# A change to a kernel

A Trainium2 kernel in raw Bass. Each change is traced through the code before it is run; then its result is given, and at the end why.

## The inputs

From the reference program:

~~~python
kernel_name = 'mk_adaln_d2_jaxref_r8_8c1278'
~~~

The reference program's inputs, by name, type and shape:

~~~text
L0_attn_x: float32 [8, 256, 128]
L0_attn_W_dkv: float32 [128, 32]
L0_attn_W_uk: float32 [32, 512]
L0_attn_W_uv: float32 [32, 512]
L0_attn_W_dq: float32 [128, 64]
L0_attn_W_uq: float32 [64, 512]
L0_attn_W_qr: float32 [64, 256]
L0_attn_W_kr: float32 [128, 32]
L0_attn_W_out: float32 [512, 128]
L0_attn_idx_wq: float32 [128, 256]
L0_attn_idx_wk: float32 [128, 64]
L0_attn_idx_w: float32 [4]
L0_attn_raw_delta: float32 [16]
L0_ffn_wqkv: float32 [2, 128, 1536]
L0_ffn_q_scale: float32 [2, 64]
L0_ffn_k_scale: float32 [2, 64]
L0_ffn_wo: float32 [2, 512, 128]
L0_ffn_ln_g: float32 [2, 128]
L0_ffn_ln_b: float32 [2, 128]
L0_ffn_w1: float32 [2, 128, 682]
L0_ffn_b1: float32 [2, 682]
L0_ffn_w2: float32 [2, 341, 128]
L0_ffn_b2: float32 [2, 128]
L0_c: float32 [8, 128]
L0_wmod: float32 [128, 768]
L1_attn_W_qkv: float32 [384, 128]
L1_attn_b_qkv: float32 [384]
L1_attn_W_out: float32 [128, 128]
L1_attn_b_out: float32 [128]
L1_ffn_gate_w: float32 [16, 128]
L1_ffn_expert_bias: float32 [16]
L1_ffn_w_gate: float32 [16, 128, 128]
L1_ffn_w_up: float32 [16, 128, 128]
L1_ffn_w_down: float32 [16, 128, 128]
L1_ffn_shared_gate_w: float32 [128, 128]
L1_ffn_shared_up_w: float32 [128, 128]
L1_ffn_shared_down_w: float32 [128, 128]
L1_c: float32 [8, 128]
L1_wmod: float32 [128, 768]
~~~

## The kernel

This version passes the check below. Parts that the changes do not touch are left out, as marked.

~~~python
import math
from contextlib import ExitStack
import numpy as np
import concourse.bass as bass
from concourse import mybir
F32 = mybir.dt.float32
BF16 = mybir.dt.bfloat16
U32 = mybir.dt.uint32
ALU = mybir.AluOpType
ACT = mybir.ActivationFunctionType
AX = mybir.AxisListType
P = 128
B, L, D = 8, 256, 128
NB = 2
PASSES = B // NB
NT = NB * L // P
W = NB * L
H, DH, DR, DC, DQ = 8, 64, 32, 32, 64
IH = 4
LW, RANKS = 64, 32
GT = L - LW
GP = 4
NG = GT // GP
GF = DC + 2 * DR
WIN = 64
HID = 341
SETUP = ("weights_loaded", "cols_set", "setup_exp", "c_act_ready", "delta_ready", "delta_sin", "mod_mm", "absorb_mm",
         "setup_done", "dve_setup_step", "act_setup_step")
HC = [128, 128, 85]
E1, TOPK = 16, 8
H1, D1 = 16, 8
WMAX = 192
EXCLUDED, FORWARD, TAKEN = -3.0e38, -1.0e30, -3.4e38
MASKED = -1.0e30
SCALE_A = float(DH + DR) ** -0.5
SCALE_1 = 1.0 / math.sqrt(D1)
ROUTE = 2.826
LN_AND_EXP = "natural_log_exp_and_others"
LN_SHIFT = 65536.0
def shape_constants():
# ... lines 41 to 49 left out
    rank = np.arange(LW, LW + RANKS).astype(f)[None, :] * np.tile(theta, 2)[:, None]
# ... lines 51 to 83 left out
    def __init__(self, eng, sem):
        self.eng, self.sem, self.n = eng, sem, 0
    def mark(self, ins):
        ins.then_inc(self.sem, 1)
        self.n += 1
        return self.n
    def wait(self, n=None):
        self.eng.wait_ge(self.sem, self.n if n is None else n)
    def link(self, ins):
        self.mark(ins)
        self.wait()
def program(nc, A, out, idx_scratch, score_scratch):
    ctx = ExitStack()
    with ctx:
        def sb(name, shape, dt=F32):
            return ctx.enter_context(nc.sbuf_tensor(name, shape, dt))
        done = ctx.enter_context(nc.semaphore("pass_done"))
        go = {n: ctx.enter_context(nc.semaphore("go_" + n)) for n in ("sp", "act", "dve", "pe")}
        sems = {}
        def sig(name):
            if name not in sems:
                sems[name] = ctx.enter_context(nc.semaphore(name))
            return sems[name]
        SAf = sb("SAf", [P, 4096])
        loads = []
        def weight(name, shape, src=None):
            t = sb("w_" + name, shape)
            loads.append((t[tuple(slice(None) for _ in shape)], A[name] if src is None else src))
            return t
        ident = weight("ident", [P, P])
# ... lines 114 to 118 left out
        source = weight("source", [P, 2])
# ... lines 120 to 125 left out
        idx_w = sb("idx_w", [P, IH])
# ... lines 127 to 154 left out
        big = sb("big", [P, 2048])
# ... lines 156 to 178 left out
        ropeC = sb("ropeC", [P, 6, DR])
        ropeS = sb("ropeS", [P, 6, DR])
# ... lines 181 to 199 left out
        ka = sb("ka", [P, NT, 2, DC + DR])
        kaT = sb("kaT", [P, W])
        kv_part = [sb(n, [P, NT, GF], BF16) for n in ("kv_hi", "kv_mid", "kv_lo")]
        kv_rem = SAf[:, 0:2 * NT * GF].rearrange("p (s k n) -> p s k n", s=2, k=NT)
        xc, sq, rstd = big[:, 0:W], big[:, W:2 * W], big[:, 2 * W:3 * W]
        irel = big[:, 0:2 * IH * WMAX].rearrange("p (s h n) -> p s h n", s=2, h=IH)
        qa = sb("qa", [P, H, DC + DR])
        qb = sb("qb", [P, H, GF])
        queries = sb("queries", [P, 4 * W + NB * GT * H])
        qaT = queries[:, 0:4 * W].rearrange("p (i n) -> p i n", i=4)
        qbT = queries[0:GF, 4 * W:].rearrange("p (b t h) -> p b t h", b=NB, h=H)
# ... lines 211 to 213 left out
        topi = sb("topi", [P, NT, RANKS], U32)
        topb = sb("topb", [P, NT, RANKS], BF16)
        kto = sb("kto", [P, 4096])
        q_abs, q_mu, q_c, q_s = (kto[:, 256 * i:256 * i + 256] for i in range(4))
        hot0 = kto[:, 0:3072].bitcast(BF16)
        oTa = kto[:, 3072:4096].rearrange("p (i n) -> p i n", i=2)
        kT = kto[:, 0:2048].rearrange("p (i n) -> p i n", i=4)
# ... lines 221 to 223 left out
        hot1 = big[:, 0:LW * RANKS // 2].bitcast(BF16)
        wide = sb("wide", [P, GT * RANKS])
        gath = wide[0:GF, :]
        idxb = wide[:, 3072:6144].bitcast(BF16)
        og = wide[0:DC, 0:GT * H].rearrange("p (t h) -> p t h", h=H)
        qiT = wide[:, 0:1024].rearrange("p (i n) -> p i n", i=2)
        kiT = wide[:, 1024:1536]
# ... lines 231 to 236 left out
        PT = sb("PT", [P, 4, 512])
# ... lines 238 to 247 left out
        ps = ctx.enter_context(nc.psum_tensor("ps", [P, 8, 512], F32))
        def pass_end(eng, name):
            eng.drain().then_inc(done, 1)
            eng.wait_ge(go[name], 1)
            eng.sem_clear(go[name])
        def cols(k):
            return slice(P * k, P * k + P)
        def bcols(b):
            return slice(L * b, L * b + L)
        def keys(T):
            return P if T == 0 else WMAX
        def key_cols(b, T):
            return slice(L * b, L * b + P) if T == 0 else slice(L * b + LW, L * b + L)
        def SA(T, width):
            return SAf[:, 2048 * T:2048 * T + H * width].rearrange("p (h n) -> p h n", h=H)
        def bc(ap, axis, n):
            v = ap.unsqueeze(axis)
            shape = list(v.shape)
            shape[axis] = n
            return v.broadcast_to(shape)
        ls1, rl1 = (t[:, 0:8, :].rearrange("p u h -> p (u h)") for t in (ls, rl))
        def probs1(u):
            return SAf[:, 1024 * (u % 4):1024 * (u % 4) + 1024].rearrange("p (e n) -> p e n", e=4)
        def turned_copy1(eng, u, which, done_):
            z = 2 * u + which
            eng.wait_ge(sig("l1_turned"), z + 1)
            if u >= 2:
                eng.wait_ge(sig("l1_pv"), u - 1)
            if which == 0:
                ins = eng.activation(PT[:, z % 4, :], ps[:, 4 + z % 3, :], ACT.Copy)
            else:
                ins = eng.tensor_copy(PT[:, z % 4, :], ps[:, 4 + z % 3, :])
            ins.then_inc(sig(done_), 1)
        SCORE_BANKS = {0: [(0, (0, 2, 4, 6)), (1, (1, 3, 5, 7))],
# ... lines 282 to 284 left out
        UNITS = {0: [(0, 0), (4, 0)], 1: [(0, 0), (0, 1), (4, 0), (4, 1)]}
        UNITS_BEFORE = [0, 2, 6, 8]
        block = ctx.enter_context(nc.Block())
        @block.sync
        def _(sp):
            for dst, src in loads:
                sp.dma_start(dst, src).then_inc(sig("weights_loaded"), 16)
            for dst, src in rows:
                n = dst.shape[-1] if len(dst.shape) == 2 else dst.shape[1] * dst.shape[2]
                flat = dst[:, :] if len(dst.shape) == 2 else dst[:, :, :].rearrange("p a n -> p (a n)")
                sp.dma_start(flat, src.to_broadcast([P, n])).then_inc(sig("weights_loaded"), 16)
            with sp.Fori(0, PASSES) as it:
                src = A["x"][bass.ds(NB * it, NB), :, :].rearrange("b (t p) d -> p (b t) d", p=P)
                sp.dma_start(x_tok[:, :, :], src).then_inc(sig("x_loaded"), 16)
                for b in range(NB):
                    sp.wait_ge(sig("top_ready"), 2 * b + 2)
                    first = LW * RANKS
                    sp.dma_start(idx_scratch[b, 0:first].rearrange("(p r) -> p r", r=RANKS),
                                 topb[LW:P, 2 * b, :]).then_inc(sig("idx_saved"), 16)
                    sp.dma_start(idx_scratch[b, first:].rearrange("(p r) -> p r", r=RANKS),
                                 topb[:, 2 * b + 1, :]).then_inc(sig("idx_saved"), 16)
                def spread(b):
                    sp.wait_ge(sig("idx_saved"), 32 * NB)
                    if b > 0:
                        sp.wait_ge(sig("gscore_mm"), 3 * b)
                        sp.wait_ge(sig("gathT_mm"), 3 * b)
                    sp.dma_start(idxb, idx_scratch[b:b + 1, :].to_broadcast([P, GT * RANKS]))\
                      .then_inc(sig("idx_spread"), 16)
                spread(0)
                for b in range(NB):
                    for n in range(3):
                        sp.wait_ge(sig("gsc_ready"), 3 * b + n + 1)
                        to = score_scratch[b, n, :].rearrange("(m q c) -> q m c", q=4, c=512)
                        sp.dma_start(to, gsc[:, n, :]).then_inc(sig("gsc_saved"), 16)
                    if b + 1 < NB:
                        spread(b + 1)
                    for n in range(3):
                        sp.wait_ge(sig("gsc_saved"), 48 * (b + 1))
                        T, p0 = (0, LW) if n == 0 else (1, LW * (n - 1))
                        if n == 0 and b > 0:
                            sp.wait_ge(sig("pt_mm"), 6 * b)
                            sp.wait_ge(sig("xg_loaded"), 192 * b)
                        dst = SA(T, keys(T) + RANKS)
                        for t in range(GP):
                            own = score_scratch[b, n, :].rearrange("(t h g u r) -> t u g h r", t=GP, h=H, g=16, u=GP)
                            sp.dma_start(dst[p0 + t:p0 + LW:GP, :, keys(T):], own[t, t])\
                              .then_inc(sig(f"gsc_back{T}"), 16)
                    for T in range(2):
                        sp.wait_ge(sig("att_prob"), 2 * b + T + 1)
                        for n in ([0] if T == 0 else [1, 2]):
                            p0 = LW if n == 0 else LW * (n - 1)
                            for t in range(GP):
                                sp.dma_start(xg[:, n, RANKS * t:RANKS * t + RANKS],
                                             SA(T, keys(T) + RANKS)[p0 + t:p0 + LW:GP, :, keys(T):])\
                                  .then_inc(sig("xg_loaded"), 16)
                sp.wait_ge(sig("a_out"), 2 * NB)
                for i in range(3):
                    sp.dma_start(experts[:, i, :, :], A["experts"][:, i, :, :]).then_inc(sig("experts_loaded"), 16)
                sp.wait_ge(sig("y_ready"), 1)
                dst = out[bass.ds(NB * it, NB), :, :].rearrange("b (t p) d -> p (b t) d", p=P)
                sp.dma_start(dst, y_tok[:, :, :]).then_inc(sig("y_stored"), 16)
                sp.wait_ge(sig("y_stored"), 16)
                pass_end(sp, "sp")
        @block.vector
        def _(dve):
# ... lines 350 to 405 left out
            with dve.Fori(0, PASSES) as it:
                st = Steps(dve, sig("dve_step"))
                st.link(dve.tensor_copy(mod[:, :, :], modT[:, :, bass.ds(NB * it, NB)]))
                def layernorm(n, src, modulate, nout):
                    dve.wait_ge(sig("ln_mean"), n + 1)
                    dve.tensor_tensor(xc, src, ps[:, 0, :], ALU.subtract).then_inc(sig("ln_centered"), 1)
                    dve.wait_ge(sig("ln_centered"), n + 1)
                    dve.wait_ge(sig("ln_rstd"), n + 1)
                    st.link(dve.tensor_tensor(xc, xc, rstd, ALU.mult))
                    modulate()
                def by_batch(c, s, dst):
                    def go_():
                        for b in range(NB):
                            dve.tensor_scalar(dst[:, bcols(b)], xc[:, bcols(b)], mod[:, c, b:b + 1], mod[:, s, b:b + 1],
                                              ALU.mult, ALU.add).then_inc(sig("ln_out"), 1)
                    return go_
                def tile_max(a, T, width, factor):
                    st.link(dve.tensor_reduce(mx[:, a % 4, :], SA(T, width)[:, :, :], AX.X, ALU.max))
                    if factor is None:
                        ins = dve.tensor_scalar(nb[:, a % 4, :], mx[:, a % 4, :], -SCALE_A, None, ALU.mult)
                    else:
                        ins = dve.scalar_tensor_tensor(nb[:, a % 4, :], mx[:, a % 4, :], -1.0, factor, ALU.mult, ALU.mult)
                    ins.then_inc(sig("att_bias"), 1)
# ... lines 429 to 439 left out
                def tile_norm(a, T, width):
                    dve.wait_ge(sig("att_exp"), a + 1)
                    st.link(dve.reciprocal(rl[:, a % 4, :], ls[:, a % 4, :]))
                    v = SA(T, width)[:, :, :]
                    dve.tensor_tensor(v, v, bc(rl[:, a % 4, :], 2, width), ALU.mult).then_inc(sig("att_prob"), 1)
                def tile_pt(a, T):
                    for u in range(len(UNITS[T])):
                        if u % 2:
                            dve.wait_ge(sig("pt_mm"), 12 * (a // 4) + UNITS_BEFORE[a % 4] + u + 1)
                            rows_ = P if UNITS[T][u][1] == 0 else LW
                            dve.tensor_copy(PT[0:rows_, u, :], ps[0:rows_, 4 + u % 3, :]).then_inc(sig("pt_dve"), 1)
# ... lines 451 to 474 left out
                for k in range(NT):
# ... lines 476 to 479 left out
                    iv = iscore[:, b, off:off + width]
                    dve.wait_ge(sig("irel"), 2 * k + 2)
                    for h in range(IH):
                        add = mask_i[:, off:off + n] if h == 0 else iv[:, 0:n]
                        st.link(dve.scalar_tensor_tensor(iv[:, 0:n], irel[:, k % 2, h, 0:n], idx_w[:, h:h + 1], add,
                                                         ALU.mult, ALU.add))
                    if T == 0:
                        st.link(dve.tensor_copy(iv[:, n:width], mask_i[:, n:width]))
                    for r in range(0, RANKS, 8):
                        st.link(dve.max(top8[:, k, r:r + 8], iv))
                        st.link(dve.max_index(topi[:, k, r:r + 8], top8[:, k, r:r + 8], iv))
                        st.link(dve.match_replace(iv, top8[:, k, r:r + 8], iv, TAKEN))
                    dve.tensor_copy(topb[:, k, :], topi[:, k, :]).then_inc(sig("top_ready"), 1)
                v8 = lambda ap: ap.rearrange("p (h n) -> p h n", h=H)
                for k in range(NT):
                    T = k % 2
                    raw = ps[:, 5 + k % 2, 0:H * DR]
                    dve.wait_ge(sig("q2_log"), k + 1)
                    st.link(dve.scalar_tensor_tensor(q_mu, raw, 0.0, q_abs, ALU.max, ALU.add))
                    if k > 0:
                        dve.wait_ge(sig("q_turned"), k)
                    for s, dsts in ((0, (qa[:, :, DC:],)), (1, (qb[:, :, DC:2 * DC], qb[:, :, 2 * DC:]))):
                        C, Sn = ropeC[:, 2 * s + T, :], ropeS[:, 2 * s + T, :]
                        st.mark(dve.tensor_tensor(v8(q_c), v8(q_mu), bc(C, 1, H), ALU.mult))
                        st.mark(dve.tensor_tensor(v8(q_s)[:, :, 0:16], v8(q_mu)[:, :, 16:32], bc(Sn[:, 0:16], 1, H), ALU.mult))
                        st.link(dve.tensor_tensor(v8(q_s)[:, :, 16:32], v8(q_mu)[:, :, 0:16], bc(Sn[:, 16:32], 1, H), ALU.mult))
                        for dst in dsts:
                            dve.tensor_tensor(dst, v8(q_c), v8(q_s), ALU.add).then_inc(sig("q_ready"), 1)
                        dve.wait_ge(sig("q_ready"), 3 * k + (1, 3)[s])
                    dve.wait_ge(sig("q_turned"), k + 1)
                    t0, t1, p0 = (0, LW, LW) if T == 0 else (LW, GT, 0)
                    for i in range(2):
                        src = ps[0:GF, 3 + i, :].rearrange("p (h t) -> p t h", h=4)[:, p0:P, :]
                        dve.tensor_copy(qbT[:, k // 2, t0:t1, 4 * i:4 * i + 4], src).then_inc(sig("qb_copied"), 1)
                for b in range(NB):
                    dve.wait_ge(sig("idx_spread"), 16 * (b + 1))
                    if b > 0:
                        dve.wait_ge(sig("gather_mm"), 12 * b)
                    dve.tensor_scalar(hot0[:, :], idxb, source[:, 0:1], None, ALU.is_equal).then_inc(sig("hot_ready"), 1)
                    dve.tensor_scalar(hot1[:, :], idxb[:, 2 * LW * RANKS:], source[:, 1:2], None, ALU.is_equal)\
                       .then_inc(sig("hot_ready"), 1)
                    dve.wait_ge(sig("hot_ready"), 2 * b + 2)
                    if b > 0:
                        dve.wait_ge(sig("gscore_mm"), 3 * b)
                        dve.wait_ge(sig("gathT_mm"), 3 * b)
                    for g in range(12):
                        dve.wait_ge(sig("gather_mm"), 12 * b + g + 1)
                        dve.tensor_tensor(gath[:, 512 * g:512 * g + 512].rearrange("p (t r) -> p t r", r=RANKS),
                                          ps[0:GF, 2 + g % 2, :].rearrange("p (t r) -> p t r", r=RANKS),
                                          bc(rank_tab[:, :], 1, 16), ALU.mult).then_inc(sig("gath_evac"), 1)
                for b in range(NB):
                    if b > 0:
# ... lines 532 to 554 left out
                def shift(n):
                    v = fT[:, :].rearrange("p (b t) -> p b t", b=NB)
                    dve.tensor_copy(sh[0:64, :, :], v[0:64, :, :]).then_inc(sig("shifted"), 1)
                    dve.tensor_copy(sh[64:P, :, 1:L], v[64:P, :, 0:L - 1]).then_inc(sig("shifted"), 1)
                    dve.wait_ge(sig("shifted"), 2 * n + 2)
                for l in range(2):
                    shift(2 * l)
                    for k in range(NT):
                        T = k % 2
# ... lines 564 to 605 left out
                    def affine():
                        dve.tensor_scalar(hT[:, :], xc, ln_gb[:, l, 0:1], ln_gb[:, l, 1:2], ALU.mult, ALU.add)\
                           .then_inc(sig("ln_out"), 1)
# ... lines 609 to 683 left out
        def _(act):
# ... lines 685 to 695 left out
            with act.Fori(0, PASSES) as it:
# ... lines 697 to 700 left out
                def layernorm(n):
                    act.wait_ge(sig("ln_centered"), n + 1)
                    act.activation(sq, xc, ACT.Square).then_inc(sig("ln_squared"), 1)
                    act.wait_ge(sig("ln_var"), n + 1)
                    st.link(act.activation(rstd, ps[:, 1, :], ACT.Ln, bias=eps_col[:, :]))
                    act.activation(rstd, rstd, ACT.Exp, scale=-0.5).then_inc(sig("ln_rstd"), 1)
                def tile_exp(a, T, width, scale):
                    act.wait_ge(sig("att_bias"), a + 1)
                    for h in range(H):
                        v = SA(T, width)[:, h, :]
                        ins = act.activation(v, v, ACT.Exp, bias=nb[:, a % 4, h:h + 1],
                                             scale=SCALE_A if scale is None else scale[:, h:h + 1],
                                             accum_out=ls[:, a % 4, h:h + 1])
                    ins.then_inc(sig("att_exp"), 1)
                def tile_pt(a, T):
                    for u in range(0, len(UNITS[T]), 2):
                        act.wait_ge(sig("pt_mm"), 12 * (a // 4) + UNITS_BEFORE[a % 4] + u + 1)
                        act.activation(PT[:, u, :], ps[:, 4 + u % 3, :], ACT.Copy).then_inc(sig("pt_act"), 1)
                def tile_out(a, dst):
                    act.wait_ge(sig("att_pv"), a + 1)
                    n = dst.shape[1]
                    act.activation(dst[:, :, cols(a % 4)], ps[:, 7, 0:n * P].rearrange("p (i n) -> p i n", i=n), ACT.Copy)\
                       .then_inc(sig("o_copied"), 1)
# ... lines 724 to 727 left out
                act.wait_ge(sig("a_proj"), 4)
                act.activation(cqT[:, :], ps[0:DQ, 2, :], ACT.Copy).then_inc(sig("a_copied"), 1)
                act.wait_ge(sig("kv_proj"), 1)
                kvp = ps[:, 6, 0:NT * (DC + DR)].rearrange("p (k n) -> p k n", k=NT)
                act.activation(kr_abs[:, :, :], kvp[:, :, DC:], ACT.Abs).then_inc(sig("kr_abs"), 1)
                act.wait_ge(sig("kr_abs"), 1)
                st.link(act.activation(kr_abs[:, :, :], kr_abs[:, :, :], ACT.Exp, scale=-1.0))
                act.activation(kr_abs[:, :, :], kr_abs[:, :, :], ACT.Ln, bias=one_col[:, :]).then_inc(sig("kr_log"), 1)
                for k in range(NT):
                    n = LW if k % 2 == 0 else WMAX
                    act.wait_ge(sig("iscore_mm"), k + 1)
                    if k >= 2:
                        act.wait_ge(sig("top_ready"), k - 1)
                    for j in range(2):
                        act.activation(irel[:, k % 2, j:j + 3:2, 0:n],
                                       ps[:, 2 + 2 * (k % 2) + j, 0:2 * n].rearrange("p (h n) -> p h n", h=2),
                                       ACT.Relu).then_inc(sig("irel"), 1)
                act.wait_ge(sig("kaT_turned"), 1)
                act.activation(kaT[:, :], ps[:, 7, :], ACT.Copy).then_inc(sig("ka_copied"), 1)
                for k in range(NT):
                    act.wait_ge(sig("q2_mm"), k + 1)
                    if k > 0:
                        act.wait_ge(sig("q_ready"), 3 * k)
                    st.link(act.activation(q_abs, ps[:, 5 + k % 2, 0:H * DR], ACT.Abs))
                    st.link(act.activation(q_abs, q_abs, ACT.Exp, scale=-1.0))
                    act.activation(q_abs, q_abs, ACT.Ln, bias=one_col[:, :]).then_inc(sig("q2_log"), 1)
                    if k > 0:
                        act.wait_ge(sig("q_turned"), k)
                    lat = ps[:, k % 2, 0:256].rearrange("p (h n) -> p h n", h=H)
                    act.activation(qa[:, :, 0:DC], lat, ACT.Copy).then_inc(sig("q_latent"), 1)
                    act.activation(qb[:, :, 0:DC], lat, ACT.Copy).then_inc(sig("q_latent"), 1)
                    act.wait_ge(sig("q_turned"), k + 1)
                    act.activation(qaT[:, :, cols(k)], ps[:, 2, :].rearrange("p (i n) -> p i n", i=4), ACT.Copy)\
                       .then_inc(sig("qa_copied"), 1)
                for b in range(NB):
                    if b > 0:
                        act.wait_ge(sig("gsc_saved"), 48 * b)
                    for n in range(3):
                        act.wait_ge(sig("gathT_mm"), 3 * b + n + 1)
                        act.activation(gathT[:, b, 16 * n:16 * n + 16, :],
                                       ps[:, n % 2, :].rearrange("p (j c) -> p j c", c=DC), ACT.Copy)\
                           .then_inc(sig("gathT_ready"), 1)
                        act.wait_ge(sig("gscore_mm"), 3 * b + n + 1)
                        act.activation(gsc[:, n, :], ps[:, 5 + n, :], ACT.Copy).then_inc(sig("gsc_ready"), 1)
                for b in range(NB):
                    for T in range(2):
# ... lines 774 to 790 left out
                    def values(b, c):
                        act.wait_ge(sig("v_mm"), 6 * l + 3 * b + c + 1)
                        r = LW if c == 2 else P
                        act.activation(vt[0:r, b, c, :], ps[0:r, 4 + c % 2, :], ACT.Copy).then_inc(sig("v_copied"), 1)
                    def squares(k):
                        m = NT * l + k
                        act.wait_ge(sig("qk_mm"), m + 1)
                        if k >= 2:
                            act.wait_ge(sig("ssq_ready"), m - 1)
                        act.activation(SAf[:, 1024 * (k % 2):1024 * (k % 2) + 1024]
                                       .rearrange("p (s n) -> p s n", s=2),
                                       ps[:, 2 * (k % 2):2 * (k % 2) + 2, :], ACT.Square).then_inc(sig("qk_squared"), 1)
# ... lines 803 to 879 left out
        def _(pe):
# ... lines 881 to 901 left out
            with pe.Fori(0, PASSES) as it:
# ... lines 903 to 906 left out
                def layernorm(n, src):
                    mm(ps[:, 0, :], mean_mat[:, :], src, start=True, stop=True).then_inc(sig("ln_mean"), 1)
                    pe.wait_ge(sig("ln_squared"), n + 1)
                    mm(ps[:, 1, :], mean_mat[:, :], sq, start=True, stop=True).then_inc(sig("ln_var"), 1)
                def tile_scores(a, T, kk):
                    b, k = (a % 4) // 2, a % 4
                    n = keys(T)
                    for bank, heads in SCORE_BANKS[T]:
                        for j, h in enumerate(heads):
                            r = slice(DH * (h % 2), DH * (h % 2) + DH)
                            last = mm(ps[:, bank, n * j:n * j + n], qaT[r, h // 2, cols(k)], kk(r, h, key_cols(b, T)),
                                      start=True, stop=True)
                    last.then_inc(sig("att_mm"), 1)
                def tile_pt(a, T, width):
                    for u, (h0, c) in enumerate(UNITS[T]):
                        first, n = (0, P) if c == 0 else (P, LW)
                        if u == 3:
                            pe.wait_ge(sig("pt_act"), pt_act(a) + 1)
                        for i in range(4):
                            last = pe.transpose(ps[0:n, 4 + u % 3, P * i:P * i + P],
                                                SA(T, width)[:, h0 + i, first:first + n], ident[:, :])
                        last.then_inc(sig("pt_mm"), 1)
                def pt_act(a):
                    return 6 * (a // 4) + UNITS_BEFORE[a % 4] // 2
# ... lines 931 to 962 left out
                for k in range(NT):
                    b, T = k // 2, k % 2
                    n = LW if T == 0 else WMAX
                    if k >= 2:
                        pe.wait_ge(sig("irel"), 2 * k - 2)
                    for h in (0, 2, 1, 3):
                        r = slice(DH * (h % 2), DH * (h % 2) + DH)
# ... lines 970 to 974 left out
                    last = pe.transpose(ps[:, 7, cols(k)], ka[:, k, :, :].rearrange("p s n -> p (s n)"), ident[:, :])
                last.then_inc(sig("kaT_turned"), 1)
                pe.wait_ge(sig("irel"), 2 * NT)
                for k in range(NT):
                    if k >= 2:
                        pe.wait_ge(sig("q_ready"), 3 * k - 3)
                        pe.wait_ge(sig("q_latent"), 2 * k - 2)
                    mm(ps[:, k % 2, 0:H * DC], cqT[:, cols(k)], w_q2[:, 0:H * DC], start=True, stop=True)
                    mm(ps[:, 5 + k % 2, 0:H * DR], cqT[:, cols(k)], w_q2[:, H * DC:], start=True, stop=True)\
                      .then_inc(sig("q2_mm"), 1)
                    pe.wait_ge(sig("q_ready"), 3 * k + 3)
                    pe.wait_ge(sig("q_latent"), 2 * k + 2)
                    if k > 0:
                        pe.wait_ge(sig("qa_copied"), k)
                        pe.wait_ge(sig("qb_copied"), 2 * k)
                    for i in range(4):
                        pe.transpose(ps[:, 2, P * i:P * i + P], qa[:, 2 * i:2 * i + 2, :].rearrange("p h n -> p (h n)"),
                                     ident[:, :])
                    for h in range(H):
                        last = pe.transpose(ps[0:GF, 3 + h // 4, P * (h % 4):P * (h % 4) + P], qb[:, h, :], ident[:, :])
                    last.then_inc(sig("q_turned"), 1)
                pe.wait_ge(sig("kv_split"), 5)
                pe.wait_ge(sig("qa_copied"), NT)
                pe.wait_ge(sig("qb_copied"), 2 * NT)
                for b in range(NB):
                    pe.wait_ge(sig("hot_ready"), 2 * b + 2)
                    for g in range(12):
                        if 12 * b + g >= 2:
# ... lines 1003 to 1010 left out
                    for n in range(3):
                        pe.wait_ge(sig("gath_evac"), 12 * b + 4 * n + 4)
                        if b > 0:
                            pe.wait_ge(sig("gsc_ready"), 3 * (b - 1) + n + 1)
                        for q in range(4):
                            for blk in range(4):
                                t = 64 * n + 16 * q + 4 * blk
                                last = mm(ps[32 * q:32 * q + 32, 5 + n, P * blk:P * blk + P],
                                          qbT[:, b, t:t + GP, :].rearrange("p t h -> p (t h)"),
                                          gath[:, RANKS * t:RANKS * t + P], start=True, stop=True)
                        last.then_inc(sig("gscore_mm"), 1)
                        if 3 * b + n >= 2:
                            pe.wait_ge(sig("gathT_ready"), 3 * b + n - 1)
                        for j in range(16):
                            c0 = P * (16 * n + j)
                            last = pe.transpose(ps[:, n % 2, DC * j:DC * j + DC], gath[0:DC, c0:c0 + P], ident[0:DC, 0:DC])
                        last.then_inc(sig("gathT_mm"), 1)
                pe.wait_ge(sig("gathT_ready"), 6)
                pe.wait_ge(sig("ka_copied"), 1)
# ... lines 1030 to 1071 left out
                    def values(b, c):
                        n = 6 * l + 3 * b + c
                        if n > 0:
                            pe.wait_ge(sig("v_copied"), n)
                        first, m = ((0, P), (LW, P), (L - LW, LW))[c]
                        mm(ps[0:m, 4 + c % 2, :], sh[:, b, first:first + m], wqkv[:, l, 1024:], start=True, stop=True)\
                          .then_inc(sig("v_mm"), 1)
                    def queries_keys(k):
                        m = NT * l + k
                        if k >= 2:
                            pe.wait_ge(sig("qk_ready"), m - 1)
                            pe.wait_ge(sig("qk_squared"), m - 1)
                        x = sh[:, k // 2, P * (k % 2):P * (k % 2) + P]
                        bank = 2 * (k % 2)
                        mm(ps[:, bank, :], x, wqkv[:, l, 0:512], start=True, stop=True)
                        mm(ps[:, bank + 1, :], x, wqkv[:, l, 512:1024], start=True, stop=True).then_inc(sig("qk_mm"), 1)
# ... lines 1088 to 1108 left out
                    def scores0(a, T):
                        k, n = a % 4, keys(T)
                        for h in range(H):
                            bank, j = (h // 4, h % 4) if T == 0 else (h // 2, h % 2)
                            last = mm(ps[:, bank, n * j:n * j + n], q_half[:, h // 2, h % 2, cols(k)],
                                      kT[:, h // 2, key_cols(k // 2, T)], start=True, stop=True)
                        last.then_inc(sig("att_mm"), 1)
                    def values0(a, T):
                        b = (a % 4) // 2
                        tile_pv(a, T, DH, lambda h, c: vt[0:(P if c == 0 else LW), b, T + c, DH * h:DH * h + DH])
# ... lines 1119 to 1157 left out
                def scores1(u):
                    k = u // 4
                    pe.wait_ge(sig("q_own"), u + 1)
                    if u >= 2:
                        pe.wait_ge(sig("l1_exp"), u - 1)
                    for e in range(4):
                        last = mm(ps[:, 2 * (u % 2) + e // 2, L * (e % 2):L * (e % 2) + L], q_own[:, u % 4, e, :],
                                  k1T[:, bcols(k // 2)], start=True, stop=True)
                    last.then_inc(sig("l1_mm"), 1)
                def turn1(u):
                    pe.wait_ge(sig("l1_exp"), u + 1)
                    for z in (2 * u, 2 * u + 1):
                        if z >= 3:
                            pe.wait_ge(sig("l1_pt_act" if (z - 3) % 2 == 0 else "l1_pt_dve"), (z - 3) // 2 + 1)
                        for i in range(4):
                            e, c = 2 * (z % 2) + i // 2, i % 2
                            last = pe.transpose(ps[:, 4 + z % 3, P * i:P * i + P], probs1(u)[:, e, P * c:P * c + P], ident[:, :])
                        last.then_inc(sig("l1_turned"), 1)
                def values1(u):
                    k, g = u // 4, u % 4
                    pe.wait_ge(sig("l1_pt_act"), u + 1)
                    pe.wait_ge(sig("l1_pt_dve"), u + 1)
                    for e in range(4):
                        for c in range(2):
                            z, i = 2 * u + e // 2, 2 * (e % 2) + c
                            last = mm(ps[32 * g:32 * g + 32, 7, cols(k)], v_own[:, 2 * (k // 2) + c, g, e, :],
                                      PT[:, z % 4, P * i:P * i + P], start=(e == 0 and c == 0), stop=(e == 3 and c == 1))
                    last.then_inc(sig("l1_pv"), 1)
# ... lines 1186 to 1208 left out
                def expert_in(e):
                    s = e % 2
                    if e >= 2:
                        pe.wait_ge(sig("e_silu"), e - 1)
                    mm(ps[:, s, :], experts[:, 0, e, :], hT[:, :], start=True, stop=True).then_inc(sig("e_gate"), 1)
                    if e >= 2:
                        pe.wait_ge(sig("e_hidden"), e - 1)
                    mm(ps[:, 2 + s, :], experts[:, 1, e, :], hT[:, :], start=True, stop=True).then_inc(sig("e_up"), 1)
                def expert_weight(e):
                    if e < E1:
                        mm(ps[:, 4 + e % 2, :], bc(ident[0:E1, e], 1, P), combT[:, :], start=True, stop=True)\
                          .then_inc(sig("e_comb"), 1)
# ... lines 1221 to 1243 left out
        def _(pool):
            pool.wait_ge(sig("setup_done"), 1)
            with pool.Fori(0, PASSES) as it:
                pool.memset(pdiag[:, :, :, :], 0.0).then_inc(sig("pdiag_zero"), 1)
                pool.wait_ge(sig("kvsrc_ready"), 1)
                hi, mid, lo = kv_part
                pool.tensor_copy(hi[:, :, :], kvsrc[:, :, :]).then_inc(sig("kv_split"), 1)
                pool.wait_ge(sig("kv_split"), 1)
                pool.tensor_tensor(kv_rem[:, 0, :, :], kvsrc[:, :, :], hi[:, :, :], ALU.subtract).then_inc(sig("kv_split"), 1)
                pool.wait_ge(sig("kv_split"), 2)
                pool.tensor_copy(mid[:, :, :], kv_rem[:, 0, :, :]).then_inc(sig("kv_split"), 1)
                pool.wait_ge(sig("kv_split"), 3)
                pool.tensor_tensor(kv_rem[:, 1, :, :], kv_rem[:, 0, :, :], mid[:, :, :], ALU.subtract)\
                    .then_inc(sig("kv_split"), 1)
                pool.wait_ge(sig("kv_split"), 4)
                pool.tensor_copy(lo[:, :, :], kv_rem[:, 1, :, :]).then_inc(sig("kv_split"), 1)
                pool.wait_ge(sig("a_out"), 2 * NB)
                pool.memset(q_half[DH:P, :, 0, :], 0.0).then_inc(sig("q_zero"), 1)
                pool.memset(q_half[0:DH, :, 1, :], 0.0).then_inc(sig("q_zero"), 1)
                pool.wait_ge(sig("f_done"), 2)
                pool.memset(v_own[:, :, :, :, :], 0.0).then_inc(sig("v_zero"), 1)
                pool.wait_ge(sig("q1_copied"), 1)
                for u in range(4 * NT):
                    k, g = u // 4, u % 4
                    if u >= 4:
                        pool.wait_ge(sig("l1_mm"), u - 3)
                    pool.tensor_tensor(q_own[:, u % 4, :, :], bc(q1T[:, cols(k)], 1, 4),
                                       bc(own_head[:, 4 * g:4 * g + 4], 2, P), ALU.mult).then_inc(sig("q_own"), 1)
                pool.drain().then_inc(done, 1)
                pool.wait_ge(done, 5)
                pool.sem_clear(done)
                for name in sorted(sems):
                    if name not in SETUP:
                        pool.sem_clear(sems[name])
                for name in sorted(go):
                    pool.sem_inc(go[name], 1)
def lay_out(a):
# ... lines 1281 to 1297 left out
    o["delta_col"] = np.tile(n["L0_attn_raw_delta"], GF // (DR // 2)).reshape(GF, 1)
# ... lines 1299 to 1327 left out
def kernel(**inputs):
# ... lines 1329 to 1332 left out
    A = {k: nc.dram_tensor("in_" + k, v.shape, mybir.dt.from_np(v.dtype), kind="ExternalInput").ap()
         for k, v in arrays.items()}
    out = nc.dram_tensor("out_x", (B, L, D), F32, kind="ExternalOutput").ap()
    idx = nc.dram_tensor("idx_scratch", (NB, GT * RANKS), BF16, kind="Internal").ap()
    scores = nc.dram_tensor("score_scratch", (NB, 3, P * 512), F32, kind="Internal").ap()
# ... lines 1338 to 1341 left out
~~~

## The check

Each version is built for the chip and then run in the instruction-level simulator with its race detector on. The run must end, and the outputs must be finite and agree with the reference within bounds. A version can fail by a data race, a semaphore race, a deadlock, NaN or inf, wrong values, a read of memory that it has not written, or a refusal by the build. The simulator fills memory that was never written with NaN and refuses most reads of bytes that still belong to an earlier tile.

## Change 1, to the kernel above

~~~diff
--- before.py
+++ after.py
@@ -200,11 +200,11 @@
         ka = sb("ka", [P, NT, 2, DC + DR])
         kaT = sb("kaT", [P, W])
         kv_part = [sb(n, [P, NT, GF], BF16) for n in ("kv_hi", "kv_mid", "kv_lo")]
-        kv_rem = SAf[:, 0:2 * NT * GF].rearrange("p (s k n) -> p s k n", s=2, k=NT)
         xc, sq, rstd = big[:, 0:W], big[:, W:2 * W], big[:, 2 * W:3 * W]
-        irel = big[:, 0:2 * IH * WMAX].rearrange("p (s h n) -> p s h n", s=2, h=IH)
-        qa = sb("qa", [P, H, DC + DR])
-        qb = sb("qb", [P, H, GF])
+        kv_rem = big[:, 0:2 * NT * GF].rearrange("p (s k n) -> p s k n", s=2, k=NT)
+        qa = [sb("qa", [P, H * (DC + DR)]), big[:, 1024:1024 + H * (DC + DR)]]
+        qa = [t[:, 0:H * (DC + DR)].rearrange("p (h n) -> p h n", h=H) for t in qa]
+        qb = [t[:, 0:H * GF].rearrange("p (h n) -> p h n", h=H) for t in (sb("qb", [P, H * GF]), SAf)]
         queries = sb("queries", [P, 4 * W + NB * GT * H])
         qaT = queries[:, 0:4 * W].rearrange("p (i n) -> p i n", i=4)
         qbT = queries[0:GF, 4 * W:].rearrange("p (b t h) -> p b t h", b=NB, h=H)
@@ -214,7 +214,7 @@
         topi = sb("topi", [P, NT, RANKS], U32)
         topb = sb("topb", [P, NT, RANKS], BF16)
         kto = sb("kto", [P, 4096])
-        q_abs, q_mu, q_c, q_s = (kto[:, 256 * i:256 * i + 256] for i in range(4))
+        irel = kto[:, 1024:4096].rearrange("p (k h n) -> p k h n", k=NT, h=IH)
         hot0 = kto[:, 0:3072].bitcast(BF16)
         oTa = kto[:, 3072:4096].rearrange("p (i n) -> p i n", i=2)
         kT = kto[:, 0:2048].rearrange("p (i n) -> p i n", i=4)
@@ -224,7 +224,7 @@
         hot1 = big[:, 0:LW * RANKS // 2].bitcast(BF16)
         wide = sb("wide", [P, GT * RANKS])
         gath = wide[0:GF, :]
-        idxb = wide[:, 3072:6144].bitcast(BF16)
+        idxb = [wide[:, 3072:6144].bitcast(BF16), SAf[:, 1024:4096].bitcast(BF16)]
         og = wide[0:DC, 0:GT * H].rearrange("p (t h) -> p t h", h=H)
         qiT = wide[:, 0:1024].rearrange("p (i n) -> p i n", i=2)
         kiT = wide[:, 1024:1536]
@@ -265,6 +265,7 @@
             shape = list(v.shape)
             shape[axis] = n
             return v.broadcast_to(shape)
+        q_tmp = [[PT[:, 2 * s + i // 2, 256 * (i % 2):256 * (i % 2) + 256] for i in range(4)] for s in range(2)]
         ls1, rl1 = (t[:, 0:8, :].rearrange("p u h -> p (u h)") for t in (ls, rl))
         def probs1(u):
             return SAf[:, 1024 * (u % 4):1024 * (u % 4) + 1024].rearrange("p (e n) -> p e n", e=4)
@@ -300,24 +301,17 @@
                     sp.wait_ge(sig("top_ready"), 2 * b + 2)
                     first = LW * RANKS
                     sp.dma_start(idx_scratch[b, 0:first].rearrange("(p r) -> p r", r=RANKS),
-                                 topb[LW:P, 2 * b, :]).then_inc(sig("idx_saved"), 16)
+                                 topb[LW:P, 2 * b, :]).then_inc(sig(f"idx_saved{b}"), 16)
                     sp.dma_start(idx_scratch[b, first:].rearrange("(p r) -> p r", r=RANKS),
-                                 topb[:, 2 * b + 1, :]).then_inc(sig("idx_saved"), 16)
-                def spread(b):
-                    sp.wait_ge(sig("idx_saved"), 32 * NB)
-                    if b > 0:
-                        sp.wait_ge(sig("gscore_mm"), 3 * b)
-                        sp.wait_ge(sig("gathT_mm"), 3 * b)
-                    sp.dma_start(idxb, idx_scratch[b:b + 1, :].to_broadcast([P, GT * RANKS]))\
-                      .then_inc(sig("idx_spread"), 16)
-                spread(0)
+                                 topb[:, 2 * b + 1, :]).then_inc(sig(f"idx_saved{b}"), 16)
+                    sp.wait_ge(sig(f"idx_saved{b}"), 32)
+                    sp.dma_start(idxb[b], idx_scratch[b:b + 1, :].to_broadcast([P, GT * RANKS]))\
+                      .then_inc(sig(f"idx_spread{b}"), 16)
                 for b in range(NB):
                     for n in range(3):
                         sp.wait_ge(sig("gsc_ready"), 3 * b + n + 1)
                         to = score_scratch[b, n, :].rearrange("(m q c) -> q m c", q=4, c=512)
                         sp.dma_start(to, gsc[:, n, :]).then_inc(sig("gsc_saved"), 16)
-                    if b + 1 < NB:
-                        spread(b + 1)
                     for n in range(3):
                         sp.wait_ge(sig("gsc_saved"), 48 * (b + 1))
                         T, p0 = (0, LW) if n == 0 else (1, LW * (n - 1))
@@ -481,7 +475,7 @@
                     dve.wait_ge(sig("irel"), 2 * k + 2)
                     for h in range(IH):
                         add = mask_i[:, off:off + n] if h == 0 else iv[:, 0:n]
-                        st.link(dve.scalar_tensor_tensor(iv[:, 0:n], irel[:, k % 2, h, 0:n], idx_w[:, h:h + 1], add,
+                        st.link(dve.scalar_tensor_tensor(iv[:, 0:n], irel[:, k, h, 0:n], idx_w[:, h:h + 1], add,
                                                          ALU.mult, ALU.add))
                     if T == 0:
                         st.link(dve.tensor_copy(iv[:, n:width], mask_i[:, n:width]))
@@ -490,33 +484,14 @@
                         st.link(dve.max_index(topi[:, k, r:r + 8], top8[:, k, r:r + 8], iv))
                         st.link(dve.match_replace(iv, top8[:, k, r:r + 8], iv, TAKEN))
                     dve.tensor_copy(topb[:, k, :], topi[:, k, :]).then_inc(sig("top_ready"), 1)
-                v8 = lambda ap: ap.rearrange("p (h n) -> p h n", h=H)
-                for k in range(NT):
-                    T = k % 2
-                    raw = ps[:, 5 + k % 2, 0:H * DR]
-                    dve.wait_ge(sig("q2_log"), k + 1)
-                    st.link(dve.scalar_tensor_tensor(q_mu, raw, 0.0, q_abs, ALU.max, ALU.add))
-                    if k > 0:
-                        dve.wait_ge(sig("q_turned"), k)
-                    for s, dsts in ((0, (qa[:, :, DC:],)), (1, (qb[:, :, DC:2 * DC], qb[:, :, 2 * DC:]))):
-                        C, Sn = ropeC[:, 2 * s + T, :], ropeS[:, 2 * s + T, :]
-                        st.mark(dve.tensor_tensor(v8(q_c), v8(q_mu), bc(C, 1, H), ALU.mult))
-                        st.mark(dve.tensor_tensor(v8(q_s)[:, :, 0:16], v8(q_mu)[:, :, 16:32], bc(Sn[:, 0:16], 1, H), ALU.mult))
-                        st.link(dve.tensor_tensor(v8(q_s)[:, :, 16:32], v8(q_mu)[:, :, 0:16], bc(Sn[:, 16:32], 1, H), ALU.mult))
-                        for dst in dsts:
-                            dve.tensor_tensor(dst, v8(q_c), v8(q_s), ALU.add).then_inc(sig("q_ready"), 1)
-                        dve.wait_ge(sig("q_ready"), 3 * k + (1, 3)[s])
-                    dve.wait_ge(sig("q_turned"), k + 1)
-                    t0, t1, p0 = (0, LW, LW) if T == 0 else (LW, GT, 0)
-                    for i in range(2):
-                        src = ps[0:GF, 3 + i, :].rearrange("p (h t) -> p t h", h=4)[:, p0:P, :]
-                        dve.tensor_copy(qbT[:, k // 2, t0:t1, 4 * i:4 * i + 4], src).then_inc(sig("qb_copied"), 1)
                 for b in range(NB):
-                    dve.wait_ge(sig("idx_spread"), 16 * (b + 1))
+                    dve.wait_ge(sig(f"idx_spread{b}"), 16)
                     if b > 0:
                         dve.wait_ge(sig("gather_mm"), 12 * b)
-                    dve.tensor_scalar(hot0[:, :], idxb, source[:, 0:1], None, ALU.is_equal).then_inc(sig("hot_ready"), 1)
-                    dve.tensor_scalar(hot1[:, :], idxb[:, 2 * LW * RANKS:], source[:, 1:2], None, ALU.is_equal)\
+                    else:
+                        dve.wait_ge(sig("kv_split"), 5)
+                    dve.tensor_scalar(hot0[:, :], idxb[b], source[:, 0:1], None, ALU.is_equal).then_inc(sig("hot_ready"), 1)
+                    dve.tensor_scalar(hot1[:, :], idxb[b][:, 2 * LW * RANKS:], source[:, 1:2], None, ALU.is_equal)\
                        .then_inc(sig("hot_ready"), 1)
                     dve.wait_ge(sig("hot_ready"), 2 * b + 2)
                     if b > 0:
@@ -736,29 +711,37 @@
                 for k in range(NT):
                     n = LW if k % 2 == 0 else WMAX
                     act.wait_ge(sig("iscore_mm"), k + 1)
-                    if k >= 2:
-                        act.wait_ge(sig("top_ready"), k - 1)
                     for j in range(2):
-                        act.activation(irel[:, k % 2, j:j + 3:2, 0:n],
+                        act.activation(irel[:, k, j:j + 3:2, 0:n],
                                        ps[:, 2 + 2 * (k % 2) + j, 0:2 * n].rearrange("p (h n) -> p h n", h=2),
                                        ACT.Relu).then_inc(sig("irel"), 1)
                 act.wait_ge(sig("kaT_turned"), 1)
                 act.activation(kaT[:, :], ps[:, 7, :], ACT.Copy).then_inc(sig("ka_copied"), 1)
-                for k in range(NT):
+                def query_parts(k):
+                    q_abs, q_mu = q_tmp[k % 2][0:2]
+                    raw = ps[:, 5 + k % 2, 0:H * DR]
                     act.wait_ge(sig("q2_mm"), k + 1)
-                    if k > 0:
-                        act.wait_ge(sig("q_ready"), 3 * k)
-                    st.link(act.activation(q_abs, ps[:, 5 + k % 2, 0:H * DR], ACT.Abs))
+                    if k >= 2:
+                        act.wait_ge(sig("q_ready"), 3 * (k - 1))
+                        act.wait_ge(sig("q_turned"), k - 1)
+                    st.link(act.activation(q_abs, raw, ACT.Abs))
                     st.link(act.activation(q_abs, q_abs, ACT.Exp, scale=-1.0))
+                    act.activation(q_mu, raw, ACT.Relu).then_inc(sig("q2_log"), 1)
                     act.activation(q_abs, q_abs, ACT.Ln, bias=one_col[:, :]).then_inc(sig("q2_log"), 1)
-                    if k > 0:
-                        act.wait_ge(sig("q_turned"), k)
                     lat = ps[:, k % 2, 0:256].rearrange("p (h n) -> p h n", h=H)
-                    act.activation(qa[:, :, 0:DC], lat, ACT.Copy).then_inc(sig("q_latent"), 1)
-                    act.activation(qb[:, :, 0:DC], lat, ACT.Copy).then_inc(sig("q_latent"), 1)
+                    act.activation(qa[k % 2][:, :, 0:DC], lat, ACT.Copy).then_inc(sig("q_latent"), 1)
+                    act.activation(qb[k % 2][:, :, 0:DC], lat, ACT.Copy).then_inc(sig("q_latent"), 1)
+                query_parts(0)
+                for k in range(NT):
+                    if k + 1 < NT:
+                        query_parts(k + 1)
                     act.wait_ge(sig("q_turned"), k + 1)
                     act.activation(qaT[:, :, cols(k)], ps[:, 2, :].rearrange("p (i n) -> p i n", i=4), ACT.Copy)\
                        .then_inc(sig("qa_copied"), 1)
+                    t0, t1, p0 = (0, LW, LW) if k % 2 == 0 else (LW, GT, 0)
+                    for i in range(2):
+                        src = ps[0:GF, 3 + i, :].rearrange("p (h t) -> p t h", h=4)[:, p0:P, :]
+                        act.activation(qbT[:, k // 2, t0:t1, 4 * i:4 * i + 4], src, ACT.Copy).then_inc(sig("qb_copied"), 1)
                 for b in range(NB):
                     if b > 0:
                         act.wait_ge(sig("gsc_saved"), 48 * b)
@@ -975,23 +958,27 @@
                     last = pe.transpose(ps[:, 7, cols(k)], ka[:, k, :, :].rearrange("p s n -> p (s n)"), ident[:, :])
                 last.then_inc(sig("kaT_turned"), 1)
                 pe.wait_ge(sig("irel"), 2 * NT)
-                for k in range(NT):
+                def queries_raw(k):
                     if k >= 2:
-                        pe.wait_ge(sig("q_ready"), 3 * k - 3)
+                        pe.wait_ge(sig("q2_log"), 2 * k - 2)
                         pe.wait_ge(sig("q_latent"), 2 * k - 2)
                     mm(ps[:, k % 2, 0:H * DC], cqT[:, cols(k)], w_q2[:, 0:H * DC], start=True, stop=True)
                     mm(ps[:, 5 + k % 2, 0:H * DR], cqT[:, cols(k)], w_q2[:, H * DC:], start=True, stop=True)\
                       .then_inc(sig("q2_mm"), 1)
+                queries_raw(0)
+                for k in range(NT):
+                    if k + 1 < NT:
+                        queries_raw(k + 1)
                     pe.wait_ge(sig("q_ready"), 3 * k + 3)
                     pe.wait_ge(sig("q_latent"), 2 * k + 2)
                     if k > 0:
                         pe.wait_ge(sig("qa_copied"), k)
                         pe.wait_ge(sig("qb_copied"), 2 * k)
                     for i in range(4):
-                        pe.transpose(ps[:, 2, P * i:P * i + P], qa[:, 2 * i:2 * i + 2, :].rearrange("p h n -> p (h n)"),
-                                     ident[:, :])
+                        pe.transpose(ps[:, 2, P * i:P * i + P],
+                                     qa[k % 2][:, 2 * i:2 * i + 2, :].rearrange("p h n -> p (h n)"), ident[:, :])
                     for h in range(H):
-                        last = pe.transpose(ps[0:GF, 3 + h // 4, P * (h % 4):P * (h % 4) + P], qb[:, h, :], ident[:, :])
+                        last = pe.transpose(ps[0:GF, 3 + h // 4, P * (h % 4):P * (h % 4) + P], qb[k % 2][:, h, :], ident[:, :])
                     last.then_inc(sig("q_turned"), 1)
                 pe.wait_ge(sig("kv_split"), 5)
                 pe.wait_ge(sig("qa_copied"), NT)
@@ -1012,8 +999,8 @@
                         pe.wait_ge(sig("gath_evac"), 12 * b + 4 * n + 4)
                         if b > 0:
                             pe.wait_ge(sig("gsc_ready"), 3 * (b - 1) + n + 1)
-                        for q in range(4):
-                            for blk in range(4):
+                        for blk in range(4):
+                            for q in range(4):
                                 t = 64 * n + 16 * q + 4 * blk
                                 last = mm(ps[32 * q:32 * q + 32, 5 + n, P * blk:P * blk + P],
                                           qbT[:, b, t:t + GP, :].rearrange("p t h -> p (t h)"),
@@ -1244,6 +1231,7 @@
         def _(pool):
             pool.wait_ge(sig("setup_done"), 1)
             with pool.Fori(0, PASSES) as it:
+                st = Steps(pool, sig("pool_step"))
                 pool.memset(pdiag[:, :, :, :], 0.0).then_inc(sig("pdiag_zero"), 1)
                 pool.wait_ge(sig("kvsrc_ready"), 1)
                 hi, mid, lo = kv_part
@@ -1257,6 +1245,23 @@
                     .then_inc(sig("kv_split"), 1)
                 pool.wait_ge(sig("kv_split"), 4)
                 pool.tensor_copy(lo[:, :, :], kv_rem[:, 1, :, :]).then_inc(sig("kv_split"), 1)
+                v8 = lambda ap: ap.rearrange("p (h n) -> p h n", h=H)
+                for k in range(NT):
+                    T = k % 2
+                    q_abs, q_mu, q_c, q_s = q_tmp[k % 2]
+                    pool.wait_ge(sig("q2_log"), 2 * k + 2)
+                    st.link(pool.tensor_tensor(q_mu, q_mu, q_abs, ALU.add))
+                    if k >= 2:
+                        pool.wait_ge(sig("q_turned"), k - 1)
+                    qa_, qb_ = qa[k % 2], qb[k % 2]
+                    for s, dsts in ((0, (qa_[:, :, DC:],)), (1, (qb_[:, :, DC:2 * DC], qb_[:, :, 2 * DC:]))):
+                        C, Sn = ropeC[:, 2 * s + T, :], ropeS[:, 2 * s + T, :]
+                        st.mark(pool.tensor_tensor(v8(q_c), v8(q_mu), bc(C, 1, H), ALU.mult))
+                        st.mark(pool.tensor_tensor(v8(q_s)[:, :, 0:16], v8(q_mu)[:, :, 16:32], bc(Sn[:, 0:16], 1, H), ALU.mult))
+                        st.link(pool.tensor_tensor(v8(q_s)[:, :, 16:32], v8(q_mu)[:, :, 0:16], bc(Sn[:, 16:32], 1, H), ALU.mult))
+                        for dst in dsts:
+                            pool.tensor_tensor(dst, v8(q_c), v8(q_s), ALU.add).then_inc(sig("q_ready"), 1)
+                        pool.wait_ge(sig("q_ready"), 3 * k + (1, 3)[s])
                 pool.wait_ge(sig("a_out"), 2 * NB)
                 pool.memset(q_half[DH:P, :, 0, :], 0.0).then_inc(sig("q_zero"), 1)
                 pool.memset(q_half[0:DH, :, 1, :], 0.0).then_inc(sig("q_zero"), 1)
~~~

### Trace

1. Hunks in order.
 - Views: `kv_rem` moves from `SAf` to `big[:, 0:768]`. `qa` and `qb` become pairs: `qa[1]` is `big[:, 1024:1536]`, `qb[1]` is `SAf[:, 0:768]`.
 - `irel` moves to `kto[:, 1024:4096]` with one slot per k. The `q_abs` group leaves `kto` for `q_tmp` in `PT`.
 - `idxb` becomes a pair: `wide[:, 3072:6144]` and `SAf[:, 1024:4096]`.
 - SP: semaphores `idx_saved{b}` and `idx_spread{b}`; both spreads are issued early and `spread(b + 1)` is removed.
 - DVE: `irel` index k; the query rope block is removed; the hot block waits on `idx_spread{b}`, and on `kv_split` 5 for b=0.
 - ACT: `top_ready` wait removed; `query_parts` runs ahead by one; ACT now copies `qbT`.
 - PE: `queries_raw` runs ahead by one; paired `qa`/`qb`; blk and q loops swapped.
 - Pool: rope block added, with `pool_step`.

2. Sizes. `kv_rem` is 2·4·96 = 768 columns, `qa[1]` is 8·64 = 512, `qb[1]` is 8·96 = 768. `irel` is 4·4·192 = 3072, which exactly fills `kto` 1024 to 4096. `idxb[1]` is 3072 fp32 columns, or 6144 bf16, equal to 192·32. No new large tensor appears, so space is no concern.

3. Does `kv_rem` in `big` meet layernorm or `hot1`? Pool waits for `kvsrc_ready`; the lines making it are left out, but its data follow the projection of the layernorm result. At the far end, `hot1` (columns 0 to 1024) is preceded by `dve.wait_ge(sig("kv_split"), 5)`, whose fifth increment comes from the last reader, `lo`. `qa[1]` starts at 1024, disjoint from both. Closed as far as printed.

4. `irel` against `hot0` (`kto[:, 0:3072]`): DVE reads `irel` through linked instructions before it writes `hot0`. ACT slots 0 to 3 are distinct, so the dropped `top_ready` wait guarded nothing that remains. PSUM banks 2 to 5 are still guarded by PE's `irel` wait of 2k−2. Closed.

5. Query pipeline counts. `q2_log` gains two per k: after k=0 it is 2, after k=3 it is 8. Pool waits 2, 4, 6, 8. PE's `queries_raw(2)` waits `q2_log` 2 and `q_latent` 2, so the k=0 readers of banks 0 and 5 have finished; `queries_raw(3)` waits 4 and 4.
 ACT `query_parts(2)` waits `q_ready` 3 and `q_turned` 1, releasing `q_tmp[0]`, `qa[0]` and `qb[0]`; k=3 waits 6 and 2. Pool repeats the `q_turned` wait before it writes `qa` or `qb`.

6. Can this cycle? PE issues raw 0 and raw 1, then waits `q_ready` 3 and `q_latent` 2. ACT part 0 needs only `q2_mm` 1, and Pool then gives 3. PE turns k=0, giving `q_turned` 1. ACT copies, then runs part 2 on raw 2, which PE issues before waiting for `q_ready` 6. For the last trip, k=3, PE waits `q_ready` 12, `q_latent` 8, `qa_copied` 3 and `qb_copied` 6, all due before ACT waits `q_turned` 4. No cycle.

7. Operand legality. The Trainium skill's PSUM page says GpSimd cannot touch PSUM. Pool's new `tensor_tensor` reads `q_mu`, `q_abs` and rope tables and writes `qa`, `qb`: all SBUF. The raw PSUM read is now ACT's `ACT.Relu` into `q_mu`. Its value, max(raw, 0) plus ln(1+exp(−|raw|)), equals the old expression. `st.link` orders Pool's `q_mu` addition before the products; the last product's link waits for all three marks. Legal.

8. The blk/q swap writes the same 16 disjoint blocks, each with its own start; no group stays open across a change of quadrant. Values are unchanged.

9. `idxb[0]` is now loaded after `top_ready` 2 instead of 4, into `wide` 3072 to 6144. `qiT` and `kiT` end at column 1536. Some other `wide` aliases are in lines 231 to 236, left out, so no finding rests there.

10. `idxb[1]` in `SAf[:, 1024:4096]`. Its writer is the SP DMA after `idx_saved1` 32. Its readers are DVE's trip b=1: `dve.tensor_scalar(hot0[:, :], idxb[b], ...)` over all 3072 fp32 columns, and `hot1` over its last third. Those run after `gather_mm` 12. `qb[1]` ends at 768, so the query phase does not touch it.

11. Who else writes `SAf` before that read completes? SP, after the spreads, enters its b=0 trip: `gsc_ready` 1, 2, 3, three stores, `gsc_saved` 48, then `sp.dma_start(dst[p0 + t:p0 + LW:GP, :, keys(T):], own[t, t])` with `dst = SA(T, keys(T) + RANKS)`.
 For T=0 the width is 160: head 7 writes columns 1248 to 1280 and head 6 writes 1088 to 1120, on partitions 64 to 127. For T=1 the width is 224 and the base 2048: head 0 writes 2240 to 2272 and head 7 writes 3808 to 3840. All of these lie inside `idxb[1]`, on partitions that DVE reads.

12. Is SP ordered after DVE's b=1 read? Following its waits backward: `gsc_saved` 48 comes from SP's own stores. `gsc_ready` 3 comes from ACT after `gathT_mm` 3 and `gscore_mm` 3. PE makes those after `gath_evac` 12, the last evacuation of b=0. On DVE, `gath_evac` 12 is followed by the b=1 trip, so `hot0` and `hot1` of b=1 are issued after the increment that starts the chain. Their completion is `hot_ready` 4, and SP waits on it nowhere. PE waits for `hot_ready` 4 only on entering b=1, after its b=0 work. The condition `if n == 0 and b > 0` adds nothing for b=0. Only ordinary DMA and engine delays separate the two.

13. Could an earlier wait cover it by accident? `idx_spread1` is awaited by DVE alone, and SP itself does not await it. So the write of `idxb[1]` by its own DMA and the `gsc_back` writes are also unordered in SP's chain: nothing leading to `gsc_ready` 3 needs `idx_spread1`. The Trainium skill's DMA page says that two DMAs on the same queue are not ordered and that the completion semaphore is the means. This is a second overlap: write against write on the same `SAf` bytes.

14. The previous version kept `idxb` only in `wide`, which `gsc_back` never touches, and its `spread(1)` waited for `gscore_mm` and `gathT_mm`. The new early spread is safe against `wide`, but not against the score rows coming back into `SAf`.

15. Semaphores: `idx_saved{b}` and `idx_spread{b}` each count one transfer group, and `pool_step` and the rest are cleared by the loop over `sems`. No fault seen.

16. Weighing. The query pipeline, `kto`, `big` and PSUM close. What stays open is `SAf` 1024 to 4096: b=0's `gsc_back` DMAs write it while nothing orders them after DVE's b=1 read of `idxb[1]`, nor after its spread. Even if timing favours the read, no semaphore edge exists on any schedule, so the race detector should object first. The forecast is a data race.

Verdict before the run: it fails with a data race (chance of passing: 5 in 100).

### Result

The version failed with a data race.

~~~text
RaceCondition: Single-core race (core 0)
WRITE(SAf) without proper synchronization with prior op READ(SAf) which is DVE instruction #179, but this WRITE is only synchronized with DVE instructions through #178. The current op is SDMA packets on HWDGE queue of SP (qSPDynamicHW) engines 0,1,2,3,4,5,6,7,8,9,10,11,12,13,14,15 (#54 on engine 0).
Prior Instruction I-536 : DVE TensorScalarPtr wait:S[gather_mm]>=12 out=[dt.bfloat16@kto_set:[[8192, 128], [1, 6144]]] in=[dt.bfloat16@SAf_set+2048:[[8192, 128], [1, 6144]], dt.float32@w_source_set:[[2, 128], [1, 1]]] op0=AluOpType.is_equal reverse0=False op1=AluOpType.bypass reverse1=False apply_transpose=False is_tensor_scalar_addr=False is_scalar_tensor_tensor=False is_tensor_tensor_scan=False negate_second_output=False  update:S[hot_ready]++1
Current Instruction I-125 :  SP DMACopy wait:S[gsc_saved]>=48 out=[dt.float32@SAf_set+262272:[[16384, 16], [160, 8], [1, 32]]] in=[dt.float32@score_scratch_set:[[128, 16], [2048, 8], [1, 32]]] queue=qSPDynamicHW mode=Copy oob_is_err=True cce_op=AluOpType.bypass single_packet=False ant_dge_precooked=False  update:S[gsc_back0]+=16
~~~

## Trying a fix

Steps 11 and 12 found this fault. Prior I-536 is DVE #179, the `hot0` compare of b=1, reading `SAf_set+2048`, which is `idxb[1]`; current I-125 is the `gsc_back0` DMA of SP, waiting only for `gsc_saved` 48. SP needs `hot_ready` 4, which covers both compares and, through DVE's `idx_spread1` wait, the write found in step 13.

~~~diff
--- before.py
+++ after.py
@@ -315,4 +315,6 @@
                     for n in range(3):
                         sp.wait_ge(sig("gsc_saved"), 48 * (b + 1))
+                        if n == 0:
+                            sp.wait_ge(sig("hot_ready"), 2 * NB)
                         T, p0 = (0, LW) if n == 0 else (1, LW * (n - 1))
                         if n == 0 and b > 0:
~~~

Both readers of `idxb[1]` raise `hot_ready`, whose final count is 4, so every score row coming back into `SAf` is ordered after them. The new wait cannot cycle: those compares need `idx_spread1`, issued before SP's loop, and `gather_mm` 12 from b=0, neither of which needs the rows brought back. The main risk is a second fault later in the pass, in left-out attention lines or the aliases of `PT` and `kto`. Chance of passing: 88 in 100.

The patched version failed with a data race.

~~~text
PsumBankConflict: PSUM bank conflict (core 0): PE WRITE(ps) and the earlier Activation READ(ps) both use PSUM bank 0, partitions 0-31, and nothing orders them: the earlier instruction is Activation instruction #68 and engine PE is only synchronized with Activation instructions through #66. Two engines may not access one 2048-byte PSUM bank within the same 32-partition quadrant at the same time, reads included and whether or not their bytes overlap (here partitions 0-127 on Activation and 0-127 on PE): the bank is one single-ported RAM per partition and the hardware does not arbitrate. On trn2 the NEFF runs to completion and NRT reports TRAINIUM_NC_ERROR_TYPE_PSUM_COLLISION (NRT_EXEC_COMPLETED_WITH_ERR, code 1004), a colliding read can return corrupted data and a colliding Activation or DVE write is mostly dropped; measured for every pairing of a PE write, an Activation read or write and a DVE read or write in one block, clean across quadrants and across banks. Order the two with a semaphore wait, or put them on different banks. (neuron-cc's scheduler fences such pairs, in a pass conc
~~~

### A second try, on top of the first

The `SAf` race is gone; this one was hidden behind it. The message is cut at its end. PE writes bank 0 while synchronised only through Activation #66; the earlier reader is Activation #68. ACT's gather loop gives the order `gathT` copy n=1, `gsc` copy n=1, `gathT` copy n=2, which fits #66 to #68. At b=1, n=0, PE waits for `gathT_ready` 2, but bank 0 was last used by b=0, n=2, whose copy makes 3. The removed `spread(b + 1)` used to cover this: it followed `gsc_ready` 3, and PE's `hot_ready` 4 depended on it. A repair can wait for 3 at b=1, n=0. PE's wait is the place, since it keeps the spread early. The `gsc_ready` wait already matches banks 5 to 7.

~~~diff
--- before.py
+++ after.py
@@ -1010,5 +1010,5 @@
                         last.then_inc(sig("gscore_mm"), 1)
                         if 3 * b + n >= 2:
-                            pe.wait_ge(sig("gathT_ready"), 3 * b + n - 1)
+                            pe.wait_ge(sig("gathT_ready"), 3 * b + max(n - 1, 0))
                         for j in range(16):
                             c0 = P * (16 * n + j)
~~~

The waits become 1 at b=0, n=2, then 3, 3 and 4 at b=1, each at or above the copy that last read the bank. Count 3 comes from ACT's b=0 trip, which needs only PE's finished b=0 work, so no cycle arises. The left-out lines of the gather and attention stages may still hold a wait that leaned on the old late spread; that is the remaining risk. Chance of passing: 84 in 100.

The patched version passed the check.

The pass, with the second message, confirms that the two waits were what these runs lacked; the patched version was not run on a chip. Both cure real races: the SP wait covers both hot compares, and the PE wait changes only `b=1, n=0`, from 2 to 3. Given up are two overlaps that were not safe: the return of the `b=0` score rows into `SAf` with DVE's `b=1` compares, and those transposes with ACT's last `b=0` copy out of bank 0. The early spreads stay. No printed line shows a third place, and no hunk was tested alone.

## Why change 1 failed

The rule, from the messages and the Trainium skill's overview page, is that engines are ordered only by semaphores. Before the change, `idxb` lay in `wide`, which the `gsc_back` DMAs never write, so the missing `hot_ready` wait did no harm. On a chip, scores could overwrite indices still being compared.

The second fault has the rule of the Trainium skill's PSUM page: two engines may not access one bank in the same quadrant at once, reads included, and the chip does not arbitrate. The bank sequence `n % 2` runs 0, 1, 0 and then 0 again at `b=1`, so a wait that lags by two copies is one short at that seam. On a chip the colliding copy could return wrong data.

The trace in hindsight. Steps 11 and 12 decided the first fault: the columns, the partitions and the wait chain recount correctly. Step 16 is false in saying that PSUM closes: the second run showed the race on bank 0, where the wait for `b=1, n=0` was 3·1+0−1 = 2. Step 14 noted the waits of the old `spread(1)` but missed the `gsc_ready` 3 order that its place carried. Step 13's second overlap, spread against `gsc_back`, is absent from the patched version through `hot_ready` 4. Step 3 leaned partly on left-out lines and never tested `qa[1]` against `rstd`, the same columns 1024 to 1536.

To carry over. When a buffer moves into shared storage and its load is issued earlier, follow each later writer of those bytes back to the completion of the last read, and list every order the old position of the load carried, including reuse of PSUM banks.
